# A change to a kernel

A Trainium2 kernel in Tile. Each change is traced through the code before it is run; then its result is given, and at the end why.

## The inputs

The reference program's inputs, by name, type and shape:

~~~text
L0_attn_x: float32 [4, 2048, 256]
L0_attn_Wq: float32 [256, 256]
L0_attn_Wk: float32 [256, 256]
L0_attn_Wv: float32 [256, 256]
L0_attn_Wb: float32 [16, 256]
L0_attn_Wo: float32 [256, 256]
L0_attn_conv_q: float32 [256, 4]
L0_attn_conv_k: float32 [256, 4]
L0_attn_conv_v: float32 [256, 4]
L0_attn_o_norm_w: float32 [16]
L0_ffn_gate_w: float32 [32, 256]
L0_ffn_gate_bias: float32 [32]
L0_ffn_expert_gate: float32 [32, 128, 256]
L0_ffn_expert_up: float32 [32, 128, 256]
L0_ffn_expert_down: float32 [32, 256, 128]
L0_ffn_shared_gate: float32 [256, 256]
L0_ffn_shared_up: float32 [256, 256]
L0_ffn_shared_down: float32 [256, 256]
L1_attn_A_log: float32 [16]
L1_attn_B: float32 [16, 256]
L1_attn_C: float32 [256, 16]
L1_attn_D: float32 [256]
L1_attn_W_delta: float32 [256, 256]
L1_attn_b_delta: float32 [256]
L1_ffn_weight: float32 [256, 256]
L1_ffn_bias: float32 [256]
~~~

## The kernel

This version passes the check below. Parts that the changes do not touch are left out, as marked.

~~~python
import itertools
from contextlib import ExitStack, nullcontext
import numpy as np
import concourse.bacc as bacc
import concourse.bass as bass
import concourse.tile as tile
from concourse import mybir
from concourse._compat import with_exitstack
from concourse.bass_utils import run_bass_kernel_spmd
from concourse.ap import dram_disjoint_views
from concourse.masks import make_identity
F32 = mybir.dt.float32
I32 = mybir.dt.int32
U32 = mybir.dt.uint32
AF = mybir.ActivationFunctionType
ALU = mybir.AluOpType
AX = mybir.AxisListType
PSUM = bass.MemoryType.PSUM
DRAM = bass.MemoryType.DRAM
P = 128
NB, SEQ, DM = 4, 2048, 256
NC2 = DM // P
NH, HD = 16, 16
T = 128
NBLK = SEQ // T
TOK = NB * T
C = 16
NF, NU = 2, 4
NK = NF * NU
HH = 4
NP = NH // 2
NE, NSH = 32, 2
NEX = NE + NSH
NG, GE = 4, NE // 4
NST = 16
TOPK = 8
GROUPS = (5, 6, 5)
NGRP = len(GROUPS)
GFIRST = [sum(GROUPS[:g]) for g in range(NGRP)]
GROUP_OF = [g for g in range(NGRP) for _ in range(GROUPS[g])]
TR = 2 * P
REG = TOK * max(GROUPS) + TR
NTILE = [TOK * n * TOPK // TR + NE for n in GROUPS]
NTC = -(-max(NTILE) // P)
BEGUN = 76
NROW = NE * REG + TR
XB = 2
AHEAD = 0.8
KC = 4
QB = 32
MAGIC = 1.5 * 2.0**20
class Shared:
    def __init__(self, ctx, tc, a):
        nc = tc.nc
        self.nc, self.tc, self.a = nc, tc, a
        self.const = ctx.enter_context(tc.tile_pool(name="const", bufs=1))
        self.dram = ctx.enter_context(tc.tile_pool(name="scratch", bufs=2, space=DRAM))
        self.ident = self.const.tile([P, P], F32, name="ident")
        make_identity(nc, self.ident)
        self.eps5 = self.fill("eps5", 1e-5)
    def fill(self, name, value, shape=(P, 1), pool=None):
        t = (pool or self.const).tile(list(shape), F32, name=name)
        self.nc.gpsimd.memset(t, value)
        return t
    def load(self, name, shape, src, pool=None):
        t = (pool or self.const).tile(shape, F32, name=name)
        self.nc.sync.dma_start(t, src)
        return t
def weave(main, points, others):
    others = [[*o, 0] for o in others]
    for j, _ in enumerate(main):
        for o in others:
            stage, n, share, _, done = o
            while o[4] < min(n, n * (j + 1) / points / share):
                next(stage, None)
                o[4] += 1
    for stage, _, _, whole, _ in others:
        if whole:
            for _ in stage:
                pass
class Layer:
    def __init__(self, ctx, tc, sh):
        pool = lambda name, bufs, **k: ctx.enter_context(tc.tile_pool(name=name, bufs=bufs, **k))
        self.sh, self.nc, self.tc = sh, tc.nc, tc
        self.banks = ExitStack()
        self.work = pool("lwork", 2)
        self.small = pool("lsmall", 2)
    def share_banks(self, mm=0, turn=0, experts=0):
        self.banks.close()
        pool = lambda name, bufs: self.banks.enter_context(
            self.tc.tile_pool(name=name, bufs=bufs, space=PSUM)
        )
        self.mm = pool("mm", mm) if mm else None
        self.turn = pool("turn", turn) if turn else None
        self.ep = pool("ep", experts) if experts else None
    def layernorm(self, x, xn=None):
        nc, small = self.nc, self.small
        st = small.tile([P, NB, 6], F32, name="st")
        mv = small.tile([P, NB, 2], F32, name="mv")
        for b in range(NB):
            nc.vector.bn_stats(st[:, b, :], x[:, b, :])
            nc.vector.bn_aggr(mv[:, b, :], st[:, b, :])
        yield
        rs = small.tile([P, NB], F32, name="rs")
        nc.scalar.activation(rs, mv[:, :, 1], AF.Sqrt, bias=self.sh.eps5)
        nc.vector.reciprocal(rs, rs)
        if xn is None:
            xn = self.work.tile([P, NB, DM], F32, name="xn", bufs=1)
        for b in range(NB):
            nc.vector.tensor_scalar(
                xn[:, b, :], x[:, b, :], mv[:, b, 0:1], rs[:, b : b + 1],
                op0=ALU.subtract, op1=ALU.mult,
            )
        yield
        return xn
    def transposed(self, xn):
        nc = self.nc
        xt = self.work.tile([P, NC2, TOK], F32, name="xt", bufs=2)
        for c in range(NC2):
            ps = self.mm.tile([P, TOK], F32, name="xps", tag="mm")
            for b in range(NB):
                nc.tensor.transpose(
                    ps[:, b * P : (b + 1) * P], xn[:, b, c * P : (c + 1) * P], self.sh.ident
                )
            nc.scalar.copy(xt[:, c, :], ps)
            yield
        return xt
def delta_layer(ctx, sh, nblk, layer, done, others):
    nc, tc, a = sh.nc, sh.tc, sh.a
    pool = lambda name, bufs, **k: ctx.enter_context(tc.tile_pool(name=name, bufs=bufs, **k))
    const = pool("dconst", 1)
    work = pool("dwork", 2)
    small = pool("dsmall", 2)
    pst = pool("dstate", 1, space=PSUM)
    pc = pool("dchunk", 1, space=PSUM)
    layer.share_banks(mm=3, turn=2)
    def load(name, shape, src):
        return sh.load(name, shape, src, pool=const)
    def load_x(i):
        x = layer.work.tile([P, NB, DM], F32, name="x", bufs=XB)
        nc.sync.dma_start(x, a["x"].rearrange("b (n p) d -> n p b d", p=P)[i])
        return x
    wqkv = load("wqkv", [P, NC2, 3, DM], a["wqkv"].rearrange("(c p) w e -> p c w e", p=P))
    convw = load("convw", [P, 3, NC2, KC], a["convw"].rearrange("w (c p) k -> p w c k", p=P))
    wb = load("wb", [P, NC2, NH], a["wb"].rearrange("(c p) e -> p c e", p=P))
    wo = load("wo", [P, NC2, DM], a["wo"].rearrange("(c p) e -> p c e", p=P))
    onw = load("onw", [P, 1], a["onw"])
    same = load("same", [P, P], a["same"])
    hsel = load("hsel", [P, P // HD], a["hsel"])
    hmask = load("hmask", [P, HH], a["hmask"])
    parity = load("parity", [P, 2], a["parity"])
    kmask = load("kmask", [P, 2], a["kmask"])
    eps6 = sh.fill("eps6", 1e-30, pool=const)
    for c in range(NC2):
        nc.scalar.mul(wo[:, c, :], wo[:, c, :], onw)
    tm = [const.tile([P, 2, NP, NB, 2 * C], F32, name=f"tm{j}") for j in range(2)]
    for t in tm:
        nc.gpsimd.memset(t, 0.0)
    state = const.tile([P, 2, 2, NC2, P], F32, name="state")
    nc.vector.memset(state, 0.0)
    sps = [pst.tile([P, 2, NC2, P], F32, name=f"sps{h}") for h in range(2)]
    halo, keys, vals, qsq, betas, grams, outer = {}, {}, {}, {}, {}, {}, {}
    def project(i):
        x = load_x(i)
        xn = yield from layer.layernorm(x, x)
        xt = yield from layer.transposed(xn)
        kq = work.tile([P, NK, NC2, NB, C, 2], F32, name="kq", bufs=3)
        vh = work.tile([P, NK, NC2, NB, C], F32, name="vh", bufs=3)
        new_halo = work.tile([P, 3, NC2, NB, KC - 1], F32, name="halo", bufs=2)
        rq = small.tile([P, NK, NH], F32, name="rq", bufs=3)
        def chunks(t):
            return t.rearrange("p b (k t) -> p k b t", t=C)
        def conv(w, c):
            ps = layer.mm.tile([P, TOK], F32, name="proj", tag="mm")
            for k in range(NC2):
                nc.tensor.matmul(
                    ps, wqkv[:, k, w, c * P : (c + 1) * P], xt[:, k, :],
                    start=(k == 0), stop=(k == NC2 - 1),
                )
            pre = work.tile([P, NB, T + KC - 1], F32, name="pre")
            if i == 0:
                nc.gpsimd.memset(pre[:, :, 0 : KC - 1], 0.0)
            else:
                nc.scalar.copy(pre[:, :, 0 : KC - 1], halo[i - 1][:, w, c])
            nc.scalar.copy(pre[:, :, KC - 1 :], ps.rearrange("p (b t) -> p b t", b=NB))
            nc.scalar.copy(new_halo[:, w, c], pre[:, :, T:])
            y = work.tile([P, NB, T], F32, name="cy", tag="t2", bufs=3)
            nc.vector.tensor_scalar(
                y, pre[:, :, 0:T], convw[:, w, c, 0:1], None, op0=ALU.mult
            )
            for k in range(1, KC):
                nc.vector.scalar_tensor_tensor(
                    y, pre[:, :, k : k + T], convw[:, w, c, k : k + 1], y,
                    op0=ALU.mult, op1=ALU.add,
                )
            return y
        pb = layer.mm.tile([NH, TOK], F32, name="pb", tag="mm")
        for k in range(NC2):
            nc.tensor.matmul(
                pb, wb[:, k, :], xt[:, k, :], start=(k == 0), stop=(k == NC2 - 1)
            )
        bet = layer.work.tile([NH, NB, NU, NF, C], F32, name="bet", tag="hs", bufs=2)
        for f in range(NF):
            nc.scalar.activation(
                bet[:, :, :, f],
                pb.rearrange("h (b f u t) -> h f b u t", b=NB, f=NF, u=NU)[:, f],
                AF.Sigmoid,
            )
        bscr = sh.dram.tile([NB, NU, NP, 2, NF * C], F32, name="bscr")
        nc.sync.dma_start(
            bscr.rearrange("b u q r m -> (q r) (b u) m"),
            bet.rearrange("h b u f t -> h (b u) (f t)"),
        )
        betas[i] = bscr
        yield
        norm = []
        for c in range(NC2):
            for w, v in ((0, 1), (1, 0)):
                y = conv(v, c)
                nc.scalar.activation(kq[:, :, c, :, :, w], chunks(y), AF.Silu)
                yield
            sq = layer.work.tile([P, NK, NB, C, 2], F32, name="sq", tag="tmp4", bufs=1)
            nc.scalar.square(sq, kq[:, :, c])
            ps = layer.mm.tile([P, NK, NB, C], F32, name="pss", tag="mm")
            nc.tensor.matmul(ps, same, sq[..., 0], start=True, stop=True)
            s = work.tile([P, NK, NB, C], F32, name="knorm", bufs=2)
            nc.scalar.activation(s, ps, AF.Sqrt, bias=eps6)
            norm.append(s)
            yield
            ps = layer.mm.tile([P, NK, P // HD], F32, name="prq", tag="mm")
            for k in range(NK):
                nc.tensor.matmul(
                    ps[:, k, :], sq[:, k].rearrange("p b t w -> p (b t w)"), hsel,
                    start=True, stop=True,
                )
            nc.vector.tensor_scalar(
# ... lines 237 to 240 left out
        for c in range(NC2):
            y = conv(2, c)
            act = work.tile([P, NK, NB, C], F32, name="act", tag="t2", bufs=3)
# ... lines 244 to 249 left out
    def gram(i):
        kq = keys[i]
        gscr = sh.dram.tile([NB * C, NF, NU, NP, 2, 2 * C], F32, name="gscr")
        for u0 in range(0, NK, 2):
            f, u = u0 // NU, u0 % NU
            gk = work.tile([P, 2, NP, 2, 2 * C], F32, name="gk", bufs=1)
            pairs = gk.rearrange("p u (c h q) r t -> p h u c (q r t)", c=NC2, h=2)
            pg = [
                layer.mm.tile([P, 2, NC2, HH * 2 * C], F32, name=f"pg{h}", tag="mm")
                for h in range(2)
            ]
            for du in range(2):
                kqd = work.tile([P, NC2 * NB, HH, 2 * C], F32, name="kqd", bufs=2)
                for h in range(HH):
                    nc.vector.tensor_scalar(
                        kqd[:, :, h, :],
                        kq[:, u0 + du].rearrange("p c b t w -> p (c b) (t w)"),
                        hmask[:, h : h + 1], None, op0=ALU.mult,
                    )
                cols = kqd.rearrange("p (c b) h t -> p c b (h t)", c=NC2)
                for c in range(NC2):
                    for h in range(2):
                        rows = slice(h * 64, (h + 1) * 64)
                        for b in range(NB):
                            nc.tensor.matmul(
                                pg[h][b * 32 : (b + 1) * 32, du, c],
                                kq[rows, u0 + du, c, b].rearrange("p t w -> p (t w)"),
                                cols[rows, c, b],
                                start=True, stop=True,
                            )
            for h in range(2):
                nc.scalar.copy(pairs[:, h], pg[h])
            nc.sync.dma_start(gscr[:, f, u : u + 2], gk[0:P:2])
            yield
        grams[i] = gscr
    def substitute(i):
        gscr = grams.pop(i)
        lq = work.tile([P, C * P + 2 * C], F32, name="lq", bufs=1)
        src = gscr.rearrange("(b j) f u q r t -> b (u q) (j f) (r t)", b=NB)
        for b in range(NB):
            nc.sync.dma_start(
                lq[b * 32 : (b + 1) * 32, 0 : C * P].rearrange("p (n m) -> p n m", m=4 * C),
                src[b],
            )
        bt = small.tile([P, 2, NF, C], F32, name="bt")
        nc.sync.dma_start(
            bt.rearrange("p r f t -> p (r f t)"),
            betas.pop(i).rearrange("b u q r m -> (b u q) (r m)"),
        )
        yield
        def main(t):
            return t[:, 0 : C * P].rearrange("p (j u t) -> p j u t", j=C, u=NU)
        def diagonal(t):
            v = t.rearrange("p (j s) -> p s j", s=P + 2)
            return v[:, 0 : P : 2 * C, :]
        e = work.tile([P, C * P + 2 * C], F32, name="e", bufs=1)
        nc.gpsimd.memset(e, 0.0)
        gam = small.tile([P, NU, C], F32, name="gam")
        nc.vector.tensor_scalar(gam, diagonal(lq), 1e-12, None, op0=ALU.max)
        nc.vector.reciprocal(gam, gam)
        gv = gam.rearrange("p (f r) t -> p f r t", f=NF)
        nc.vector.tensor_tensor(gv, gv, bt.rearrange("p r f t -> p f r t"), op=ALU.mult)
        nc.vector.tensor_copy(diagonal(e), gam)
        ng = small.tile([P, NU, C], F32, name="ng")
        nc.vector.tensor_scalar(ng, gam, -1.0, None, op0=ALU.mult)
        kk = lq[:, 0 : C * P].rearrange("p (j t w) -> p w j t", j=C, w=2)[:, 0]
        nc.vector.tensor_tensor(
            kk, kk,
            ng.rearrange("p u t -> p (u t)").unsqueeze(1).broadcast_to([P, C, NU * C]),
            op=ALU.mult,
        )
        lqv, ev = main(lq), main(e)
        yield
        for j in range(C):
            n, m = j + 1, 2 * C - (2 * j + 1)
            t = work.tile([P, n, NU, m], F32, name="step", tag="step", bufs=1)
            nc.vector.tensor_tensor(
                t,
                lqv[:, j : j + 1, :, 2 * j + 1 :].broadcast_to([P, n, NU, m]),
                ev[:, 0:n, :, 2 * j : 2 * j + 1].broadcast_to([P, n, NU, m]),
                op=ALU.mult,
            )
            nc.vector.tensor_tensor(
                ev[:, 0:n, :, 2 * j + 1 :], ev[:, 0:n, :, 2 * j + 1 :], t, op=ALU.add
            )
            yield
        escr = sh.dram.tile([NF, C, 2, P, 2 * C], F32, name="escr")
        for f in range(NF):
            for r in range(2):
                nc.sync.dma_start(
                    escr[f, :, r].rearrange("j l t -> l j t"), ev[:, :, f * 2 + r, :]
                )
        outer[i] = escr.rearrange("f j r l t -> f (j r) (l t)")
    def load_t(i, g):
        t = tm[g % 2]
        f, u = g // 2, g % 2 * 2
        for b in range(NB):
            l = (b * 32 + u * NP) * 2 * C
            nc.sync.dma_start(
                t[b * 32 : (b + 1) * 32, :, :, b].rearrange("j u p t -> j (u p) t"),
                outer[i][f, :, l : l + 2 * NP * 2 * C].rearrange("j (l t) -> j l t", t=2 * C),
            )
    def chain():
        parts = {0: prepare(0, 0)}
        for i in range(nblk):
            ot = work.tile([P, NC2, NB, T], F32, name="ot", bufs=1)
            for k in range(NK):
                n = i * NK + k + 1
                if n < nblk * NK:
                    parts[n] = prepare(*divmod(n, NK))
                    yield
                if k % NU == 0:
                    ro = work.tile([P, NU, DM], F32, name="ro", bufs=2)
                with tc.high_priority():
                    finish(i, k, *parts.pop(n - 1), ro[:, k % NU, :])
                yield
                if k % NU == NU - 1:
                    normalise(k // NU, ro, qsq[i], ot)
                    yield
            output(i, ot)
            yield
    def prepare(i, k):
        if k % 2 == 0:
            load_t(i, k // 2)
        kq, vh = keys[i], vals[i]
        tmk = tm[k // 2 % 2][:, k % 2]
        twice = work.tile([P, 2, NC2, NB * C, 2], F32, name="twice", bufs=1)
        for w, src in ((0, vh[:, k]), (1, kq[:, k, :, :, :, 0])):
            nc.vector.tensor_copy(
                twice[:, w],
                src.rearrange("p c b t -> p c (b t)")
                .unsqueeze(3)
                .broadcast_to([P, NC2, NB * C, 2]),
            )
        vk = layer.turn.tile([P, 2, NC2, P], F32, name="vk", tag="tr")
        for w in range(2):
            for c in range(NC2):
                nc.tensor.transpose(
                    vk[:, w, c, :], twice[:, w, c].rearrange("p n r -> p (n r)"), sh.ident
                )
        vkm = work.tile([P, 2, NP, 2, HD], F32, name="vkm")
        pairs = vk.rearrange("p w c (q r d) -> p (w c q) r d", r=2, d=HD)
        for r in range(2):
            nc.scalar.activation(
                vkm.rearrange("p w q r d -> p (w q) r d")[:, :, r, :], pairs[:, :, r, :],
                AF.Copy, scale=parity[:, r : r + 1],
            )
        kr = work.tile([P, 2, DM], F32, name="kr")
        for h in range(2):
            nc.scalar.activation(
                kr[:, h, :], vk[:, 1].rearrange("p c d -> p (c d)"),
                AF.Copy, scale=kmask[:, h : h + 1],
            )
        c0 = pc.tile([P, 2, DM], F32, name="c0")
        for p in range(NP):
            nc.tensor.matmul(
                c0[:, :, p * 32 : (p + 1) * 32], tmk[:, p].rearrange("p b t -> p (b t)"),
                vkm[:, :, p].rearrange("p w r d -> p w (r d)"),
                start=(p == 0), stop=False, skip_group_check=True,
            )
        wr = work.tile([P, DM], F32, name="wr", bufs=1)
        nc.scalar.copy(wr, c0[:, 1])
        wt = layer.turn.tile([P, NC2, NB, C, 2], F32, name="wt", tag="tr")
        for c in range(NC2):
            nc.tensor.transpose(
                wt[:, c].rearrange("p b t w -> p (b t w)"), wr[:, c * P : (c + 1) * P],
                sh.ident,
            )
        wq = work.tile([P, NC2, NB, C, 2], F32, name="wq")
        nc.scalar.mul(wq[..., 0], wt[..., 0], -1.0)
        nc.vector.tensor_tensor(
            wq[..., 1], kq[:, k, :, :, :, 1], wt[..., 1], op=ALU.subtract
        )
        return c0, wq, kr
    def finish(i, k, c0, wq, kr, ro):
        for c in range(NC2):
            for b in range(NB):
                nc.tensor.matmul(
                    c0[b * 32 : (b + 1) * 32, 0, c * P : (c + 1) * P],
                    wq[:, c, b].rearrange("p t w -> p (t w)"),
                    state[:, b // 2, b % 2, c, :],
                    start=False, stop=True, skip_group_check=True,
                )
        nc.scalar.copy(ro, c0[:, 0])
        if i == nblk - 1 and k == NK - 1:
            return
        for h2 in range(2):
            for c in range(NC2):
                for h in range(2):
                    rows = slice(h * 64, (h + 1) * 64)
                    nc.tensor.matmul(
                        sps[h][:, h2, c, :],
                        kr[rows, h2, c * P : (c + 1) * P], ro[rows, c * P : (c + 1) * P],
                        start=(i == 0 and k == 0 and h2 == 0 and c == 0), stop=True,
                        skip_group_check=True,
                    )
        for h in range(2):
            nc.vector.tensor_tensor(
                state[:, h].rearrange("p b c m -> p (b c) m"),
                sps[h].rearrange("p b c m -> p (b c) m"),
                same.unsqueeze(1).broadcast_to([P, 2 * NC2, P]), op=ALU.mult,
            )
    def normalise(f, ro, rq, ot):
        sq = layer.work.tile([P, NU, DM], F32, name="osq", tag="tmp4", bufs=1)
        nc.scalar.square(sq, ro)
        ss = small.tile([P, NU, NH], F32, name="oss")
        nc.vector.tensor_reduce(
            ss.rearrange("p u h -> p (u h)"),
            sq.rearrange("p u (h d) -> p (u h) d", d=HD), axis=AX.X, op=ALU.add,
        )
        nc.vector.tensor_tensor(ss, ss, rq[:, f * NU : (f + 1) * NU, :], op=ALU.add)
        nc.scalar.activation(ss, ss, AF.Sqrt, scale=1.0 / HD)
        nc.vector.reciprocal(ss, ss)
        heads = ro.rearrange("p u (h d) -> p (u h) d", d=HD)
        nc.vector.tensor_tensor(
            heads, heads,
            ss.rearrange("p u h -> p (u h)").unsqueeze(2).broadcast_to([P, NU * NH, HD]),
            op=ALU.mult,
        )
        for c in range(NC2):
            po = layer.mm.tile([P, NU, NB, C, 2], F32, name="po", tag="mm")
            for u in range(NU):
                nc.tensor.transpose(
                    po[:, u].rearrange("p b t w -> p (b t w)"),
                    ro[:, u, c * P : (c + 1) * P], sh.ident,
                )
            nc.scalar.copy(
                ot[:, c, :, f * NU * C : (f + 1) * NU * C].rearrange(
                    "p b (u t) -> p u b t", u=NU
                ),
                po[..., 1],
            )
    def output(i, ot):
        x = load_x(i)
        for b0 in range(0, NB, 2):
            ps = layer.mm.tile([P, 2, DM], F32, name="pso", tag="mm")
            for j in range(2):
                for c in range(NC2):
                    nc.tensor.matmul(
                        ps[:, j, :], ot[:, c, b0 + j, :], wo[:, c, :],
                        start=(c == 0), stop=(c == NC2 - 1),
                    )
            nc.vector.tensor_tensor(
                x[:, b0 : b0 + 2, :], x[:, b0 : b0 + 2, :], ps, op=ALU.add
            )
        done(i, x)
    def ahead(i):
        yield from project(i)
        yield from gram(i)
    for stage in (ahead(0), substitute(0), ahead(1)):
        for _ in stage:
            pass
    steps = chain()
    for i in range(nblk):
        points = 2 * NK + 3
        block = itertools.islice(steps, points)
        side = []
        if i + 1 < nblk:
            side.append((substitute(i + 1), 20, 0.65, True))
        if i + 2 < nblk:
            side.append((ahead(i + 2), 23, 0.95, True))
        if i == GFIRST[1] + 1:
            layer.share_banks(mm=2, turn=1, experts=2)
        weave(block, points, side + others(i))
    for _ in steps:
        pass
class Router:
    def __init__(self, ctx, sh, layer, xs, rt):
        nc, a, small = sh.nc, sh.a, layer.small
        const = ctx.enter_context(sh.tc.tile_pool(name="rconst", bufs=1))
        ident = sh.ident
        def load(name, shape, src):
            return sh.load(name, shape, src, pool=const)
        gatew = load("gatew", [P, NC2, NE], a["gatew"].rearrange("(c p) e -> p c e", p=P))
        gateb = load("gateb", [P, NE], a["gateb"].partition_broadcast(P))
        lower = load("lower", [P, NG, NG], a["lower"].partition_broadcast(P))
        first = load("first", [P, NE], a["first"])
        earlier = load("earlier", [P, P], a["earlier"])
        rowno = load("rowno", [P, 1], a["rowno"])
        tileno = load("tileno", [P, NTC], a["tileno"])
        wgs = load("wgs", [P, NSH, NC2, P], a["wgs"])
        wus = load("wus", [P, NSH, NC2, P], a["wus"])
        wds = load("wds", [P, NSH, DM], a["wds"])
        ones = sh.fill("ones", 1.0, (P, P), pool=const)
        zeros = sh.fill("zeros", 0.0, (P, DM), pool=const)
        state = {}
        def choose(xt):
            pl = layer.mm.tile([P, NB, NE], F32, name="pl", tag="mm")
            for b in range(NB):
                for k in range(NC2):
                    nc.tensor.matmul(
                        pl[:, b, :], xt[:, k, b * P : (b + 1) * P], gatew[:, k, :],
                        start=(k == 0), stop=(k == NC2 - 1),
                    )
            score = small.tile([P, NB, NE], F32, name="score", bufs=1)
            nc.scalar.activation(score, pl, AF.Sigmoid)
            choice = small.tile([P, NB, NE], F32, name="choice", bufs=1)
            nc.vector.tensor_tensor(
                choice, score, gateb.unsqueeze(1).broadcast_to([P, NB, NE]), op=ALU.add
            )
            top = small.tile([P, NB * NG, 8], F32, name="top", bufs=1)
            grp = choice.rearrange("p b (g e) -> p (b g) e", g=NG)
            for j in range(NB * NG):
                nc.vector.max(top[:, j, :], grp[:, j, :])
            yield
            gs = small.tile([P, NB, NG], F32, name="gs")
            nc.vector.tensor_tensor(
                gs.rearrange("p b g -> p (b g)"), top[:, :, 0], top[:, :, 1], op=ALU.add
            )
            rival = gs.unsqueeze(2).broadcast_to([P, NB, NG, NG])
            own = gs.unsqueeze(3).broadcast_to([P, NB, NG, NG])
            gt = small.tile([P, NB, NG, NG], F32, name="gt", bufs=1)
            eq = small.tile([P, NB, NG, NG], F32, name="eq", bufs=1)
            nc.vector.tensor_tensor(gt, rival, own, op=ALU.is_gt)
            nc.vector.tensor_tensor(eq, rival, own, op=ALU.is_equal)
            nc.vector.tensor_tensor(
                eq, eq, lower.unsqueeze(1).broadcast_to([P, NB, NG, NG]), op=ALU.mult
            )
            nc.vector.tensor_tensor(gt, gt, eq, op=ALU.add)
            gm = small.tile([P, NB * NG], F32, name="gm")
            nc.vector.tensor_reduce(
                gm, gt.rearrange("p b g h -> p (b g) h"), axis=AX.X, op=ALU.add
            )
            nc.vector.tensor_scalar(gm, gm, 2.0, None, op0=ALU.is_lt)
            masked = small.tile([P, NB, NE], F32, name="masked", bufs=1)
            nc.vector.tensor_tensor(
                masked.rearrange("p b (g e) -> p (b g) e", g=NG), grp,
                gm.unsqueeze(2).broadcast_to([P, NB * NG, GE]), op=ALU.mult,
            )
            nc.vector.tensor_scalar(masked, masked, 0.0, None, op0=ALU.add)
            yield
            best = small.tile([P, NB, 8], F32, name="best")
            rest = small.tile([P, NB, NE], F32, name="rest", bufs=1)
            for b in range(NB):
                nc.vector.max(best[:, b, :], masked[:, b, :])
                nc.vector.match_replace(
                    out=rest[:, b, :], in_to_replace=best[:, b, :], in_values=masked[:, b, :],
                    imm_value=-3.0e38,
                )
            yield
            chosen = small.tile([P, NB, NE], F32, name="chosen", bufs=1)
            nc.vector.tensor_tensor(chosen, rest, masked, op=ALU.not_equal)
            nc.vector.tensor_tensor(rest, chosen, score, op=ALU.mult)
            tot = small.tile([P, NB], F32, name="tot")
            nc.vector.tensor_reduce(tot, rest, axis=AX.X, op=ALU.add)
            nc.vector.tensor_scalar(tot, tot, 1e-20, None, op0=ALU.add)
            nc.vector.reciprocal(tot, tot)
            weight = small.tile([P, NB, NE], F32, name="weight", bufs=1)
            for b in range(NB):
                nc.vector.tensor_scalar(
                    weight[:, b, :], rest[:, b, :], tot[:, b : b + 1], 2.5,
                    op0=ALU.mult, op1=ALU.mult,
                )
            yield
            return chosen, weight
        def place(i, chosen, weight, count):
            g = GROUP_OF[i]
            pc = layer.mm.tile([P, NE], F32, name="pc", tag="mm")
            pr = layer.mm.tile([P, NB, NE], F32, name="pr", tag="mm")
            nc.tensor.matmul(pc, ident, count, start=True, stop=False)
            for b in range(NB):
                nc.tensor.matmul(pc, ones, chosen[:, b, :], start=False, stop=(b == NB - 1))
            nc.tensor.matmul(
                pr, ident, count.unsqueeze(1).broadcast_to([P, NB, NE]), start=True, stop=False
            )
            nc.tensor.matmul(pr, earlier, chosen, start=False, stop=False)
            for b in range(1, NB):
                nc.tensor.matmul(
                    pr[:, b:, :], ones, chosen[:, 0 : NB - b, :], start=False, stop=(b == NB - 1)
                )
            count = small.tile([P, NE], F32, name="count")
            nc.scalar.copy(count, pc)
            yield
            row = small.tile([P, NB, NE], F32, name="place", bufs=1)
            nc.vector.tensor_tensor(
                row, pr, first.unsqueeze(1).broadcast_to([P, NB, NE]), op=ALU.add
            )
            nc.vector.tensor_tensor(row, row, chosen, op=ALU.mult)
            mine = small.tile([P, NB, TOPK], F32, name="mine")
            for b in range(NB):
                nc.vector.max(mine[:, b, :], row[:, b, :])
            pick = layer.work.tile([P, NB, TOPK, NE], F32, name="pick", tag="tmp4", bufs=1)
            nc.vector.tensor_tensor(
                pick, row.unsqueeze(2).broadcast_to([P, NB, TOPK, NE]),
                mine.unsqueeze(3).broadcast_to([P, NB, TOPK, NE]), op=ALU.is_equal,
            )
            nc.vector.tensor_tensor(
                pick, pick, weight.unsqueeze(2).broadcast_to([P, NB, TOPK, NE]), op=ALU.mult
            )
            nc.vector.tensor_reduce(
                rt["weight"][:, i].rearrange("p b k -> p (b k)"),
                pick.rearrange("p b k e -> p (b k) e"), axis=AX.X, op=ALU.add,
            )
            places = rt["place"][g].rearrange("p (i b k) -> p i b k", b=NB, k=TOPK)
            nc.vector.tensor_scalar(places[:, i - GFIRST[g]], mine, -1.0, None, op0=ALU.add)
            rows = small.tile([P, NB, TOPK], U32, name="rows")
            nc.vector.tensor_copy(rows, places[:, i - GFIRST[g]])
            yield
            return count, rows
        def stage_route(i, x, count, views):
            xn = yield from layer.layernorm(x)
            xt = yield from layer.transposed(xn)
            chosen, weight = yield from choose(xt)
            count, rows = yield from place(i, chosen, weight, count)
            for b in range(NB):
                yield
                for k in range(TOPK):
                    nc.gpsimd.indirect_dma_start(
                        views[((i - GFIRST[GROUP_OF[i]]) * NB + b) * TOPK + k],
                        bass.IndirectOffsetOnAxis(ap=rows[:, b, k : k + 1], axis=0),
                        xn[:, b, :], None, bounds_check=NROW - 1,
                    )
            hs = []
            for e in range(NSH):
                pg = layer.mm.tile([P, TOK], F32, name="pg", tag="mm")
                pu = layer.mm.tile([P, TOK], F32, name="pu", tag="mm")
                for ps, w in ((pg, wgs), (pu, wus)):
                    for k in range(NC2):
                        nc.tensor.matmul(
                            ps, w[:, e, k, :], xt[:, k, :], start=(k == 0), stop=(k == NC2 - 1)
                        )
                h = layer.work.tile([P, TOK], F32, name="hs", bufs=2)
                nc.scalar.activation(h, pg, AF.Silu)
                nc.vector.tensor_tensor(h, h, pu, op=ALU.mult)
                hs.append(h)
                yield
            for b0 in range(0, NB, 2):
                ps = layer.mm.tile([P, 2, DM], F32, name="pss", tag="mm")
                for j in range(2):
                    for e in range(NSH):
                        nc.tensor.matmul(
                            ps[:, j, :], hs[e][:, (b0 + j) * P : (b0 + j + 1) * P], wds[:, e, :],
                            start=(e == 0), stop=(e == NSH - 1),
# ... lines 683 to 686 left out
        def route(i, x):
            g = GROUP_OF[i]
            if i == GFIRST[g]:
                state["views"] = dram_disjoint_views(
                    rt["rows"][g], (GROUPS[g] * NB * TOPK + 2 * NE + 2)
                )
                for h in range(2):
# ... lines 694 to 696 left out
                state["count"] = small.tile([P, NE], F32, name="count")
                nc.vector.memset(state["count"], 0.0)
            state["count"] = yield from stage_route(i, x, state["count"], state["views"])
            if i == GFIRST[g] + GROUPS[g] - 1:
                yield from end_group(g, state["count"], state["views"])
        self.route = route
        def end_group(g, count, views):
            pad = small.tile([P, NE], F32, name="pad", bufs=1)
            nc.vector.scalar_tensor_tensor(pad, count, -1.0, first, op0=ALU.add, op1=ALU.add)
            nc.vector.tensor_scalar(pad, pad, rowno, None, op0=ALU.add)
            padi = small.tile([P, 2, NE], U32, name="padi", bufs=1)
            nc.vector.tensor_copy(padi[:, 0], pad)
            nc.vector.tensor_scalar(padi[:, 1], pad, float(P), None, op0=ALU.add)
            for e in range(NE):
                for h in range(2):
                    nc.gpsimd.indirect_dma_start(
                        views[GROUPS[g] * NB * TOPK + 2 * e + h],
                        bass.IndirectOffsetOnAxis(ap=padi[:, h, e : e + 1], axis=0),
                        zeros, None, bounds_check=NROW - 1,
                    )
            yield
            tiles = small.tile([P, NE], I32, name="tiles", bufs=1)
            nc.vector.tensor_scalar(tiles, count, float(TR - 1), None, op0=ALU.add)
            nc.vector.tensor_scalar(tiles, tiles, 8, None, op0=ALU.arith_shift_right)
            ntile = small.tile([P, NE], F32, name="ntile")
            nc.vector.tensor_copy(ntile, tiles)
            ends = small.tile([P, NE], F32, name="ends")
# ... lines 724 to 726 left out
            skip = small.tile([P, NE], F32, name="skip")
# ... lines 728 to 731 left out
            at = layer.work.tile([P, GROUPS[g] * NB * TOPK], F32, name="at", tag="hs", bufs=2)
            nc.vector.tensor_copy(at, mine)
            for e in range(1, NE):
                step = layer.work.tile(
                    [P, GROUPS[g] * NB * TOPK], F32, name="place1", tag="tmp4", bufs=1
                )
                nc.vector.tensor_scalar(
# ... lines 739 to 744 left out
            past = small.tile([P, NTC, NE], F32, name="past", bufs=1)
# ... lines 746 to 749 left out
            ex = small.tile([P, NTC], F32, name="ex")
# ... lines 751 to 754 left out
            r0 = small.tile([P, NTC], F32, name="r0")
# ... lines 756 to 761 left out
            table = small.tile([P, 2, NTC], I32, name="table")
# ... lines 763 to 765 left out
class Experts:
    def __init__(self, ctx, sh, layer, rt, ahead):
        tc = sh.tc
        self.ahead = ahead
        pool = lambda name, bufs, **k: ctx.enter_context(tc.tile_pool(name=name, bufs=bufs, **k))
        self.sh, self.layer, self.rt = sh, layer, rt
        self.work = pool("ework", 2)
    def group(self, g, lag, lo, hi):
        sh, layer, rt, work = self.sh, self.layer, self.rt, self.work
        nc, tc, ident = sh.nc, sh.tc, sh.ident
        def after(ins):
            return nullcontext() if ins is None else tc.issue_after(ins.ins)
        table = work.tile([1, 2, NTC * P], I32, name="tablerow", bufs=1)
        nc.sync.dma_start(table, rt["table"][g].unsqueeze(0))
        last, rows, hidden = None, {}, {}
        def load(t):
# ... lines 782 to 785 left out
            w = work.tile([P, 6 * P], F32, name="we", bufs=self.ahead)
            nc.sync.dma_start(w, sh.a["wexp"][bass.ds(e, 1)].rearrange("a p m -> p (a m)"))
            xg = work.tile([P, 2, DM], F32, name="xg", bufs=max(2, self.ahead - 1))
# ... lines 789 to 791 left out
            px = layer.ep.tile([P, NC2, 2, P], F32, name="px", tag="ep")
# ... lines 793 to 795 left out
            xt = work.tile([P, NC2, TR], F32, name="xe")
            nc.scalar.copy(xt, px.rearrange("p c n t -> p c (n t)"))
            rows[t] = w, xt
        def widen(t):
            w, xt = rows.pop(t)
            gu = layer.ep.tile([P, 2, TR], F32, name="gu", tag="ep")
# ... lines 802 to 808 left out
            h = work.tile([P, TR], F32, name="he")
# ... lines 810 to 812 left out
        def narrow(t):
            w, h = hidden.pop(t)
            py = layer.ep.tile([P, 2, DM], F32, name="py", tag="ep")
            for n in range(2):
                nc.tensor.matmul(
                    py[:, n, :], h[:, n * P : (n + 1) * P], w[:, 4 * P :], start=True, stop=True
                )
            y = work.tile([P, 2, DM], F32, name="ye", bufs=max(1, self.ahead // 3))
            nc.scalar.copy(y, py)
            nc.scalar.dma_start(rt["out"][g][t].rearrange("n p d -> p n d"), y)
        for t in range(lo, hi + 2 * lag):
            for j, stage in enumerate((load, widen, narrow)):
                if lo <= t - j * lag < hi:
                    stage(t - j * lag)
            if t >= lo + 2 * lag:
                yield
def last_layers(ctx, sh, layer, xs, xout, rt):
    nc, tc, a = sh.nc, sh.tc, sh.a
    pool = lambda name, bufs, **k: ctx.enter_context(tc.tile_pool(name=name, bufs=bufs, **k))
# ... lines 832 to 837 left out
    def load(name, shape, src):
        return sh.load(name, shape, src, pool=const)
    def load_x(i):
        x = work.tile([P, NB, DM], F32, name="x", bufs=4)
        nc.sync.dma_start(x, xs[i])
        return x
    def normed():
        return work.tile([P, NB, DM], F32, name="xn", bufs=2)
    one = sh.fill("one", 1.0, pool=const)
    meanw = sh.fill("meanw", 1.0 / DM, (P, NST), pool=const)
    def load_y(i):
# ... lines 849 to 851 left out
        for b in range(NB):
            y = work.tile([P, TOPK, DM], F32, name="y", bufs=4)
            for k in range(TOPK):
# ... lines 855 to 859 left out
                )
            ys.append(y)
        return ys
    def quantize(dst, src, nblk):
        n = nblk * QB
        def temp(name):
            return work.tile([P, n], F32, name=name, tag="t2", bufs=6)
        def blocks(t):
            return t.rearrange("p (g k) -> p g k", k=QB)
        sc = small.tile([P, nblk], F32, name="qsc")
        nc.vector.tensor_reduce(
            sc, blocks(src), axis=AX.X, op=ALU.max, apply_absolute_value=True
        )
        nc.vector.tensor_scalar(sc, sc, 1.0 / 7.5, 1e-30, op0=ALU.mult, op1=ALU.max)
        ri = small.tile([P, nblk], F32, name="qri")
        nc.vector.reciprocal(ri, sc)
        y = temp("qy")
        nc.vector.tensor_tensor(
            blocks(y), blocks(src), ri.unsqueeze(2).broadcast_to([P, nblk, QB]), op=ALU.mult
        )
        e = temp("qe")
# ... lines 881 to 892 left out
        nc.vector.tensor_tensor(
            blocks(dst), blocks(r), sc.unsqueeze(2).broadcast_to([P, nblk, QB]), op=ALU.mult
        )
    w1 = const.tile([P, NC2, DM], F32, name="w1")
    l1 = {}
    def prepare_second_layer():
# ... lines 899 to 904 left out
        diag = const.tile([P, NC2, P], F32, name="diag")
# ... lines 906 to 911 left out
        neg_a = const.tile([NST, 1], F32, name="neg_a")
# ... lines 913 to 915 left out
        hstate = const.tile([NST, NB], F32, name="hstate")
        nc.vector.memset(hstate, 0.0)
        l1["h"] = hstate
        for o in range(NC2):
            wraw = work.tile([P, DM], F32, name="wraw", tag="wraw", bufs=1)
            nc.sync.dma_start(wraw, a["w1"][o * P : (o + 1) * P, :])
            wq = work.tile([P, DM], F32, name="wq", tag="wq", bufs=1)
            quantize(wq, wraw, DM // QB)
            ps = layer.mm.tile([P, NC2, P], F32, name="wps", tag="mm")
# ... lines 925 to 927 left out
    def stage_sum(i):
        x, ys = load_x(i), load_y(i)
        x_of[i] = x
        for b in range(NB):
            for k in range(TOPK):
                nc.vector.scalar_tensor_tensor(
                    x[:, b, :], ys[b][:, k, :], rt["weight"][:, i, b, k : k + 1], x[:, b, :],
                    op0=ALU.mult, op1=ALU.add,
                )
            yield
    def stage_scan(i):
# ... lines 939 to 941 left out
        pd = layer.mm.tile([NST, TOK], F32, name="pd", tag="mm")
        for c in range(NC2):
            pz = layer.mm.tile([P, TOK], F32, name="pz", tag="mm")
# ... lines 945 to 950 left out
            zp = work.tile([P, TOK], F32, name="zp", tag="t2", bufs=6)
            nc.vector.tensor_scalar(zp, pz, bias, 0.0, op0=ALU.add, op1=ALU.max)
            zl = work.tile([P, TOK], F32, name="zl", tag="t2", bufs=6)
# ... lines 954 to 959 left out
        pbx = layer.mm.tile([NST, TOK], F32, name="pbx", tag="mm")
# ... lines 961 to 964 left out
        da = small.tile([NST, TOK], F32, name="da", tag="row", bufs=3)
        nc.scalar.activation(da, pd, AF.Exp, scale=l1["neg_a"])
        bx = small.tile([NST, TOK], F32, name="bx", tag="row", bufs=3)
        nc.scalar.copy(bx, pbx)
        nc.vector.tensor_tensor(bx, bx, pd, op=ALU.mult)
        hs = small.tile([NST, TOK], F32, name="hs", tag="row", bufs=3)
# ... lines 971 to 980 left out
        for b0 in range(0, NB, 2):
            ps = layer.mm.tile([P, 2, DM], F32, name="psy", tag="mm")
            for j in range(2):
                cols = slice((b0 + j) * T, (b0 + j + 1) * T)
                nc.tensor.matmul(ps[:, j, :], hs[:, cols], l1["ct"], start=True, stop=False)
                for c in range(NC2):
                    nc.tensor.matmul(
# ... lines 988 to 991 left out
    def stage_ffn(i):
# ... lines 993 to 1001 left out
        for b0 in range(0, NB, 2):
            ps = layer.mm.tile([P, 2, DM], F32, name="psf", tag="mm")
            for j in range(2):
                cols = slice((b0 + j) * T, (b0 + j + 1) * T)
                for c in range(NC2):
                    nc.tensor.matmul(
                        ps[:, j, :], xt[:, c, cols], w1[:, c, :], start=(c == 0), stop=False
                    )
                nc.tensor.matmul(ps[:, j, :], ones, l1["bias"], start=False, stop=True)
            nc.vector.tensor_tensor(x[:, b0 : b0 + 2, :], x[:, b0 : b0 + 2, :], ps, op=ALU.add)
        nc.sync.dma_start(xout[i], x)
# ... lines 1013 to 1016 left out
def block_kernel(ctx: ExitStack, tc: tile.TileContext, a: dict, out: bass.AP):
    nblk = a.get("nblk", NBLK)
    sh = Shared(ctx, tc, a)
    keep = ctx.enter_context(tc.tile_pool(name="keep", bufs=1, space=DRAM))
    xs = [keep.tile([P, NB, DM], F32, name=f"xs{i}") for i in range(nblk)]
    rt = {
        "rows": [tc.nc.dram_tensor(f"rows{g}", (NROW, DM), F32).ap() for g in range(NGRP)],
        "out": [keep.tile([NTILE[g], 2, P, DM], F32, name=f"outs{g}") for g in range(NGRP)],
        "table": [keep.tile([2, NTC * P], I32, name=f"table{g}") for g in range(NGRP)],
        "place": [
            sh.const.tile([P, GROUPS[g] * NB * TOPK], F32, name=f"place{g}") for g in range(NGRP)
        ],
        "weight": sh.const.tile([P, nblk, NB, TOPK], F32, name="weightof"),
    }
    with tc.block(schedule_with_timeline_sim=True):
        layer = Layer(ctx, tc, sh)
        early = (NTILE[0] + BEGUN) / (nblk - GFIRST[1] - 1)
        late = (NTILE[1] + NTILE[2] - BEGUN) / GFIRST[2]
        tiles = Experts(ctx, sh, layer, rt, 2)
        tiles = itertools.chain(
            tiles.group(0, 0, 0, NTILE[0]), tiles.group(1, 0, 0, BEGUN)
        )
        with ExitStack() as part:
            router = Router(part, sh, layer, xs, rt)
            ready = {}
            def others(i):
                out = []
                if i - 1 in ready:
                    out.append((router.route(i - 1, ready.pop(i - 1)), 24, 0.6, True))
                if i > GFIRST[1]:
                    out.append((tiles, early, 1, False))
                return out
            delta_layer(part, sh, nblk, layer, ready.__setitem__, others)
            for _ in router.route(nblk - 1, ready.pop(nblk - 1)):
                pass
            for _ in tiles:
                pass
            layer.share_banks()
        with ExitStack() as part:
            layer.share_banks(mm=4, experts=4)
            tiles = Experts(part, sh, layer, rt, 6)
            tiles = itertools.chain(
                tiles.group(1, 1, BEGUN, NTILE[1]), tiles.group(2, 1, 0, NTILE[2])
            )
            total, scan, product = last_layers(
                part, sh, layer, xs, out.rearrange("b (n p) d -> n p b d", p=P), rt
            )
            for i in range(nblk + 2):
                side = []
                if 0 < i <= nblk:
                    side.append((scan(i - 1), 8, 1, True))
                if i < nblk:
                    side.append((total(i), 5, 1, True))
                if i < GFIRST[2]:
                    side.append((tiles, late, 1, i == GFIRST[2] - 1))
                weave(product(i - 2) if i > 1 else range(6), 6, side)
            layer.share_banks()
def _layout(v):
    def c(x):
        return np.ascontiguousarray(x)
    def up(w, n):
        return w.reshape(n, P, NC2, P).transpose(3, 0, 2, 1)
# ... lines 1079 to 1085 left out
    return {
# ... lines 1087 to 1096 left out
        "onw": c(np.tile(v["L0_attn_o_norm_w"], P // HD).reshape(P, 1)),
# ... lines 1098 to 1114 left out
        "first": c(np.tile(np.arange(NE, dtype=np.float32) * REG + 1, (P, 1))),
# ... lines 1116 to 1126 left out
def kernel(**inputs):
    arrays = _layout({k: np.asarray(x) for k, x in inputs.items()})
    nc = bacc.Bacc("TRN2", target_bir_lowering=False, num_devices=1)
    args = {
        name: nc.dram_tensor(
# ... lines 1132 to 1135 left out
    out = nc.dram_tensor("out_x", (NB, SEQ, DM), F32, kind="ExternalOutput").ap()
# ... lines 1137 to 1141 left out
~~~

## The check

Each version is built for the chip and then run in the instruction-level simulator with its race detector on. The run must end, and the outputs must be finite and agree with the reference within bounds. A version can fail by a data race, a semaphore race, a deadlock, NaN or inf, wrong values, a read of memory that it has not written, or a refusal by the build. The simulator fills memory that was never written with NaN and refuses most reads of bytes that still belong to an earlier tile. Tile gives a tile its slot at its first write; tiles of one tag take their slots in the order in which the code first writes them, while other ready work may be reordered; a deadlock over slots is found when the kernel is built. The race detector takes semaphore waits and drains, with what follows from them, as order. Queue order serves between TensorE's matmuls and transposes, except in the row-tile case below; on another engine it does not order a compute instruction's write after an earlier compute instruction's read, whatever the distance. It also counts as data races, when nothing orders them, two engines on one PSUM bank and 32-partition quadrant, reads included; two matmuls from different row tiles of one tiling mode into one bank and quadrant; and two Pool instructions in which different Q7 cores both read or both write the same 16 partitions, the cores being counted from each operand's start partition. A wait on an engine's compute instruction covers its earlier compute instructions. Most reads of SBUF or PSUM bytes last written under another tensor's name are refused, padding included.

## Change 1, to the kernel above

~~~diff
--- before.py
+++ after.py
@@ -34,7 +34,7 @@
 NG, GE = 4, NE // 4
 NST = 16
 TOPK = 8
-GROUPS = (5, 6, 5)
+GROUPS = (4, 7, 5)
 NGRP = len(GROUPS)
 GFIRST = [sum(GROUPS[:g]) for g in range(NGRP)]
 GROUP_OF = [g for g in range(NGRP) for _ in range(GROUPS[g])]
@@ -42,7 +42,7 @@
 REG = TOK * max(GROUPS) + TR
 NTILE = [TOK * n * TOPK // TR + NE for n in GROUPS]
 NTC = -(-max(NTILE) // P)
-BEGUN = 76
+BEGUN = 70
 NROW = NE * REG + TR
 XB = 2
 AHEAD = 0.8
~~~

### Trace

1. Diff, hunk by hunk.
- `GROUPS = (4, 7, 5)`: GFIRST goes from [0,5,11] to [0,4,11]. REG goes from 3328 to 3840, NTILE (16n+32) from (112,128,112) to (96,144,112), NTC from 1 to 2, and NROW from 106752 to 123136. This touches the sizes of `rows{g}`, `outs{g}`, `table{g}`, `place{g}`, `past`, `ex`, `r0`, `tablerow`, and every trip count taken from GFIRST or NTILE.
- `BEGUN = 70`: this moves the split of group 1's tiles between the two phases, and so `early` and `late`.

2. Do the sizes hold? `first` is e*REG+1, at most 31*3840+1 = 119041. Row numbers stay below 123136, exact in fp32 (below 2^24). `at` and `place1` are 7*32*4 = 896 B, inside tags `hs` and `tmp4`, which already hold 2048 and 4096 B tiles. The `place{g}` total is 16*32 words both before and after. `tablerow` grows from 1024 to 2048 B, in two pools in the second phase; that growth is small. Some lines of end_group that use NTC, and the lines of load that read the table, are left out. The printed shapes carry NTC throughout, including `tileno` as [P, NTC].

3. Does the bank change stay in step? `share_banks(mm=2, turn=1, experts=2)` runs at i == GFIRST[1]+1 = 5. `if i > GFIRST[1]` first appends `tiles` at i = 5. `layer.ep` therefore exists before the first `load`, and this question closes.

4. Is group 0's table written before it is read? Block 3 is routed at i = 4, and `i == GFIRST[g] + GROUPS[g] - 1` is 3, so `end_group(0)` runs there. The route entry is `whole`, so it is finished inside that weave. `tiles` starts at i = 5, after it.

5. When does group 1's table get written? Its blocks are 4 to 10. `route(10)` is appended at i = 11 with n = 24 and share 0.6. Its call limit at trip j is 24*(j+1)/19/0.6: 2.1 at j = 0, so three calls, and it reaches 24 only at j = 11. `end_group(1)` follows all of `stage_route`, which begins with layernorm, transposed, choose and place. It cannot have run at j = 0.

6. When does `tiles` reach group 1? early = (96+70)/(16-4-1) = 166/11 = 15.09. In weave the count restarts at 0 for each block, and `while o[4] < min(n, n * (j + 1) / points / share)` has limit 15.09 at j = 18, so it makes 16 calls, not 15. chain yields 8+8+2+1 = 19 times a block, so `points` = 19 is met for i = 5 to 10. Six blocks at 16 calls give 96.
 With lag 0, `group(0, 0, 0, 96)` yields once per t, 96 times. All of group 0 is spent at the end of i = 10.

7. Middle trip: i = 11, j = 0. The limit is 0.79, so one call is made, the 97th. It ends the first generator, and `itertools.chain` enters `tiles.group(1, 0, 0, BEGUN)` in that same call. It executes `nc.sync.dma_start(table, rt["table"][g].unsqueeze(0))` with g = 1, then `load(0)`. Step 5 puts the write of `table1` many trips later.

8. Could Tile order the read after the write? It tracks dependencies as instructions are traced, so a later write only becomes a write after this read. `table1` is a tile of `keep`, and the only producer visible is group 1's `end_group`. The read finds bytes nobody has written.

9. Does the old count resolve? early was 188/10 = 18.8, 19 calls a block. Blocks 6 to 10 gave 95 of 112, so group 1 was entered on the 18th call of i = 11, when 18.8*(j+1)/19 exceeds 17: j = 17. Route had reached its 24 calls by j = 11. The order held there and is lost here.

10. Second phase, briefly: late = (144+112-70)/11 = 16.9, 17 calls a trip. Before `total(4)` at i = 4, 68 of group 1's 74 remaining tiles are done (the old numbers were 75 against 52). Tiles 138 to 143 may be unwritten when `load_y` gathers. Whether any row there is used depends on the expert counts, so this is only possible.

11. Weighing: the read of `table1` at i = 11 is fixed by program order on every schedule, and comes before the possible fault of step 10. Expected outcome: refusal of a read of never-written DRAM. A lesser chance is that the build itself objects to the tile with no earlier write.

Verdict before the run: it reads memory that it has not written, or goes out of bounds (chance of passing: 4 in 100).

### Result

The version read memory that it had not written, or went out of bounds.

~~~text
RuntimeError: Attempt to read data for DRAM tensor table1_89 accessed memory that's uninitialized
~~~

## Trying a fix

Steps 5 to 7 found it: `table1_89` in the message is group 1's table, read on the 97th call, before `end_group(1)` is traced. The repair must hold group 1 back until that route ends. Step 10's shortfall is the same pacing slip, so `late` is mended too.

~~~diff
--- before.py
+++ after.py
@@ -1031,6 +1031,12 @@
     with tc.block(schedule_with_timeline_sim=True):
         layer = Layer(ctx, tc, sh)
-        early = (NTILE[0] + BEGUN) / (nblk - GFIRST[1] - 1)
-        late = (NTILE[1] + NTILE[2] - BEGUN) / GFIRST[2]
+        early = min(
+            (NTILE[0] + BEGUN) / (nblk - GFIRST[1] - 1),
+            NTILE[0] // (GFIRST[2] - GFIRST[1]),
+        )
+        late = max(
+            (NTILE[1] + NTILE[2] - BEGUN) / GFIRST[2],
+            (NTILE[1] - BEGUN) / GFIRST[1],
+        )
         tiles = Experts(ctx, sh, layer, rt, 2)
         tiles = itertools.chain(
~~~

`early` becomes 13, so blocks 5 to 11 take 91 of 96 tiles and group 1 starts at i = 12, after route(10); the final drain takes the rest. `late` becomes 18.5, 19 calls a trip, 76 against 74 before `total(4)`. The main risk is hidden: NTC is now 2, and the left-out lines that build and read the table may not have been exercised with it. Changed interleaving is a smaller risk. Chance of passing: 77 in 100.

The patched version passed the check.

The pass confirms the `early` hunk: the table read now follows its write. Step 10's possible shortfall is not the same slip, as the try called it: `early` let group 1 start too soon, while `late` may let it end too late. The `late` hunk was not tested alone. Its need rests on left-out `load_y`, and its 76 calls on partly left-out `stage_ffn`. The patched version was not run on a chip. The patch cures the fault and gives up overlap: 143 calls fit in blocks 5 to 15, leaving 23 tiles to the drain after `delta_layer`.

## Why change 1 failed

The rule is the check's: most reads need an earlier write, this DMA's read of group 1's table among them. Tile tracks hazards in traced order, so a later write cannot be placed before the read. Before the change, 19 calls a block from i = 6 brought the entry to i = 11, j = 17, after block 10's route had had its 24 calls.

The fault is not the simulator's alone: the expert work would take table words that this run had not yet written.

The trace in hindsight. Steps 6 and 7 decided it, and step 5 gave the other half: three route calls at that point.

Step 5 rested on `end_group`, partly left out, for the place of the table's write; the message confirms that the read came before any write.

Step 10's possible second fault, tiles 138 to 143 missing before `total(4)`, was never run by itself and leans on left-out `load_y` and on `product`'s yield count. The patched version raises `late` as well, so its pass does not show whether that fault was real. The doubt about the build objecting is settled: the program was built and the run refused the read. The second column of tiles that NTC = 2 brings, left open in step 2, passed with the patched version.

To carry over. When a change moves group sizes or a split count that paces interleaved generators, recount the calls per block, rounded up, and check that the call which enters the next group comes after the stage that writes that group's table.
